# A change to a kernel

A Trainium2 kernel in Tile for eight cores. Each change is traced through the code before it is run; then its result is given, and at the end why.

## The reference

~~~python
import numpy as np
import jax
import jax.numpy as jnp
def _softmax(x, axis=-1):
    return jax.nn.softmax(x, axis=axis)
def _gelu(x):
    return jax.nn.gelu(x, approximate=True)
def _silu(x):
    return jax.nn.silu(x)
def _sigmoid(x):
    return jax.nn.sigmoid(x)
def _layernorm(x, axis=-1, eps=1e-05):
    m = jnp.mean(x, axis=axis, keepdims=True)
    v = jnp.var(x, axis=axis, keepdims=True)
    return (x - m) / jnp.sqrt(v + eps)
def _scatter_add(tgt, idx, src, axis=0):
    return tgt.at[idx].add(src)
def _segment_sum(src, seg, n):
    return jax.ops.segment_sum(src, seg, n)
kernel_name = 'mk_seq_postln_d1_jaxref_r4_46268c'
def setup_float32(seed: int=0):
    np.random.seed(seed)
    _w = jnp.asarray
    def _L0_attn_setup():
        import jax, jax.numpy as jnp
        import numpy as np
        N_HEADS = 16
        def _alibi_causal_mask(T, n_heads, dtype):
            slopes = (1.0 / jnp.power(2.0, jnp.arange(1, n_heads + 1, dtype=dtype)))[:, None, None]
            idx = jnp.arange(T)
            rel = (idx[None, :] - idx[:, None]).astype(dtype)
            alibi = jnp.tril(rel)
            causal = jnp.where(idx[None, :] > idx[:, None], -jnp.inf, 0.0).astype(dtype)
            return (alibi + causal)[None, :, :] * slopes
        key = jax.random.key(0)
        ks = jax.random.split(key, 5)
        B, T, C = (2, 512, 256)
        scale = 0.02
        return {'x': jax.random.normal(ks[0], (B, T, C), dtype=jnp.float32), 'W_attn': jax.random.normal(ks[1], (C, 3 * C), dtype=jnp.float32) * scale, 'b_attn': jax.random.normal(ks[2], (3 * C,), dtype=jnp.float32) * scale, 'W_proj': jax.random.normal(ks[3], (C, C), dtype=jnp.float32) * scale, 'b_proj': jax.random.normal(ks[4], (C,), dtype=jnp.float32) * scale}
    _L0_attn_in = _L0_attn_setup()
    def _L0_ffn_setup():
        import jax, jax.numpy as jnp
        import numpy as np
        D_IN, D_HID = (256, 1024)
        def _ternary(key, shape):
            return jax.random.randint(key, shape, -1, 2).astype(jnp.float32)
        def _tlin(x, w, s):
            return jnp.einsum('bsi,oi->bso', x, w) * s
        key = jax.random.key(0)
        ks = jax.random.split(key, 12)
        inv = lambda fan: 1.0 / np.sqrt(fan).astype(np.float32)
        return {'x': jax.random.normal(ks[0], (4, 512, D_IN), dtype=jnp.float32), 'w1_w': _ternary(ks[1], (D_HID, D_IN)), 'w1_s': jax.random.uniform(ks[2], (D_HID,), dtype=jnp.float32) * inv(D_IN), 'w2_w': _ternary(ks[3], (D_HID, D_IN)), 'w2_s': jax.random.uniform(ks[4], (D_HID,), dtype=jnp.float32) * inv(D_IN), 'h1_w': _ternary(ks[5], (D_HID, D_HID)), 'h1_s': jax.random.uniform(ks[6], (D_HID,), dtype=jnp.float32) * inv(D_HID), 'h2_w': _ternary(ks[7], (D_HID, D_HID)), 'h2_s': jax.random.uniform(ks[8], (D_HID,), dtype=jnp.float32) * inv(D_HID), 'w3_w': _ternary(ks[9], (D_IN, D_HID)), 'w3_s': jax.random.uniform(ks[10], (D_IN,), dtype=jnp.float32) * inv(D_HID)}
    _L0_ffn_in = _L0_ffn_setup()
    _d = {'L0_attn_x': _L0_attn_in['x'], 'L0_attn_W_attn': _L0_attn_in['W_attn'], 'L0_attn_b_attn': _L0_attn_in['b_attn'], 'L0_attn_W_proj': _L0_attn_in['W_proj'], 'L0_attn_b_proj': _L0_attn_in['b_proj'], 'L0_ffn_w1_w': _L0_ffn_in['w1_w'], 'L0_ffn_w1_s': _L0_ffn_in['w1_s'], 'L0_ffn_w2_w': _L0_ffn_in['w2_w'], 'L0_ffn_w2_s': _L0_ffn_in['w2_s'], 'L0_ffn_h1_w': _L0_ffn_in['h1_w'], 'L0_ffn_h1_s': _L0_ffn_in['h1_s'], 'L0_ffn_h2_w': _L0_ffn_in['h2_w'], 'L0_ffn_h2_s': _L0_ffn_in['h2_s'], 'L0_ffn_w3_w': _L0_ffn_in['w3_w'], 'L0_ffn_w3_s': _L0_ffn_in['w3_s']}
    _x0 = _d['L0_attn_x']
    _d['L0_attn_x'] = jax.random.normal(jax.random.fold_in(jax.random.key(0), 1), (1, 4096, 256), dtype=_x0.dtype)
    del _x0
    return _d
def reference_float32(L0_attn_x, L0_attn_W_attn, L0_attn_b_attn, L0_attn_W_proj, L0_attn_b_proj, L0_ffn_w1_w, L0_ffn_w1_s, L0_ffn_w2_w, L0_ffn_w2_s, L0_ffn_h1_w, L0_ffn_h1_s, L0_ffn_h2_w, L0_ffn_h2_s, L0_ffn_w3_w, L0_ffn_w3_s):
    def _L0_attn_ref(x, W_attn, b_attn, W_proj, b_proj):
        import jax, jax.numpy as jnp
        import numpy as np
        N_HEADS = 16
        def _alibi_causal_mask(T, n_heads, dtype):
            slopes = (1.0 / jnp.power(2.0, jnp.arange(1, n_heads + 1, dtype=dtype)))[:, None, None]
            idx = jnp.arange(T)
            rel = (idx[None, :] - idx[:, None]).astype(dtype)
            alibi = jnp.tril(rel)
            causal = jnp.where(idx[None, :] > idx[:, None], -jnp.inf, 0.0).astype(dtype)
            return (alibi + causal)[None, :, :] * slopes
        B, T, C = x.shape
        H = N_HEADS
        D = C // H
        qkv = x @ W_attn + b_attn
        q, k, v = jnp.split(qkv, 3, axis=-1)
        q = q.reshape(B, T, H, D).transpose(0, 2, 1, 3)
        k = k.reshape(B, T, H, D).transpose(0, 2, 1, 3)
        v = v.reshape(B, T, H, D).transpose(0, 2, 1, 3)
        att = jnp.einsum('bhtd,bhsd->bhts', q, k) / jnp.sqrt(jnp.asarray(D, x.dtype))
        att = att + _alibi_causal_mask(T, H, x.dtype)[None]
        att = jax.nn.softmax(att, axis=-1)
        y = jnp.einsum('bhts,bhsd->bhtd', att, v)
        y = y.transpose(0, 2, 1, 3).reshape(B, T, C)
        return y @ W_proj + b_proj
    def _L0_ffn_ref(x, w1_w, w1_s, w2_w, w2_s, h1_w, h1_s, h2_w, h2_s, w3_w, w3_s):
        import jax, jax.numpy as jnp
        import numpy as np
        D_IN, D_HID = (256, 1024)
        def _ternary(key, shape):
            return jax.random.randint(key, shape, -1, 2).astype(jnp.float32)
        def _tlin(x, w, s):
            return jnp.einsum('bsi,oi->bso', x, w) * s
        h = jax.nn.silu(_tlin(x, w1_w, w1_s)) * _tlin(x, w2_w, w2_s)
        h = jax.nn.gelu(_tlin(h, h1_w, h1_s), approximate=False)
        h = jax.nn.gelu(_tlin(h, h2_w, h2_s), approximate=False)
        return _tlin(h, w3_w, w3_s)
    x = L0_attn_x
    x = _layernorm(x + _L0_attn_ref(x, L0_attn_W_attn, L0_attn_b_attn, L0_attn_W_proj, L0_attn_b_proj), axis=-1)
    x = _layernorm(x + _L0_ffn_ref(x, L0_ffn_w1_w, L0_ffn_w1_s, L0_ffn_w2_w, L0_ffn_w2_s, L0_ffn_h1_w, L0_ffn_h1_s, L0_ffn_h2_w, L0_ffn_h2_s, L0_ffn_w3_w, L0_ffn_w3_s), axis=-1)
    return x
_drawn_inputs = setup_float32
def setup_float32(seed=0):
    import zlib
    import numpy as np
    out = dict(_drawn_inputs(seed))
    spreads = {}
    factors = {'L0_attn_W_attn': 3.072,
     'L0_attn_b_attn': 7.598,
     'L0_attn_W_proj': 2.872,
     'L0_attn_b_proj': 2.899,
     'L0_ffn_w1_w': 8.0,
     'L0_ffn_w1_s': 8.0,
     'L0_ffn_w2_w': 8.0,
     'L0_ffn_w2_s': 8.0,
     'L0_ffn_h1_w': 8.0,
     'L0_ffn_h1_s': 8.0,
     'L0_ffn_h2_w': 8.0,
     'L0_ffn_h2_s': 8.0,
     'L0_ffn_w3_w': 8.0,
     'L0_ffn_w3_s': 8.0}
    for name, (base, spread) in spreads.items():
        noise = np.random.default_rng([zlib.crc32(name.encode()), seed]).standard_normal(out[name].shape)
        drawn = base * np.exp(spread * noise) if base else spread * noise
        out[name] = jnp.asarray(drawn.astype(out[name].dtype))
    for name, factor in factors.items():
        out[name] = (out[name] * factor).astype(out[name].dtype)
    return out
def setup_inputs():
    return {k: jnp.asarray(v).astype(jnp.bfloat16) for k, v in setup_float32(0).items()}
def reference(**inputs):
    out = reference_float32(**{k: v.astype(jnp.float32) for k, v in inputs.items()})
    return jax.tree.map(lambda v: v.astype(jnp.bfloat16), out)
~~~

## The kernel

This version passes the check below. Lines that stand in the diff are not repeated here, as marked.

~~~python
import ml_dtypes
import numpy as np
import concourse.bass as bass
import concourse.tile as tile
from concourse import mybir
BF = mybir.dt.bfloat16
F32 = mybir.dt.float32
ACT = mybir.ActivationFunctionType
ALU = mybir.AluOpType
T, C, H, D, HID = 4096, 256, 16, 16, 1024
NR = 8
# ... lines 12 to 88 stand in the diff
        tc.tile_pool(name="small", bufs=4) as small,
        tc.tile_pool(name="pp", bufs=3) as ppool,
        tc.tile_pool(name="sps", bufs=3, space=bass.MemoryType.PSUM) as sps,
        tc.tile_pool(name="accps", bufs=1, space=bass.MemoryType.PSUM) as accps,
# ... lines 93 to 109 stand in the diff
        QT = per.tile([128, 4, 512], BF, name="QT")
        V = per.tile([128, 32, 16, 18], BF, name="V")
        yT = per.tile([128, 4, 512], BF, name="yT")
        z32 = per.tile([128, 4, 256], F32, name="z32")
        zT = per.tile([128, 2, 512], BF, name="zT")
        w1T = per.tile([128, 2, HID], BF, name="w1T")
        w2T = per.tile([128, 2, HID], BF, name="w2T")
# ... lines 117 to 272 stand in the diff
            ve = small.tile([128, 1], F32, name="ve")
            rstd = small.tile([128, 1], F32, name="rstd")
            nc.vector.bn_stats(st[:], r)
            nc.vector.bn_aggr(mv[:], st[:])
            nc.vector.tensor_scalar(out=ve[:], in0=mv[:, 1:2], scalar1=1e-5, scalar2=None, op0=ALU.add)
            nc.gpsimd.tensor_tensor(out=rstd[:], in0=ve[:], in1=mhalf[:], op=ALU.pow)
            return mv, rstd
        def u_proj(c):
            def f():
                ps = genps.tile([128, 256], F32, name="psk", tag="gen")
                for g in range(4):
                    nc.tensor.matmul(
                        ps[:], lhsT=yT[:, g, 128 * c : 128 * c + 128], rhs=wp[:, g, :], start=(g == 0), stop=(g == 3)
                    )
                r = rot.tile([128, 256], F32, name="r1", tag="r1")
                nc.vector.tensor_tensor(out=r[:], in0=ps[:], in1=xown[:, c, :], op=ALU.add)
                mv, rstd = layernorm_stats(r[:])
                nc.vector.tensor_scalar(
                    out=z32[:, c, :], in0=r[:], scalar1=mv[:, 0:1], scalar2=rstd[:, 0:1], op0=ALU.subtract, op1=ALU.mult
                )
# ... lines 293 to 299 stand in the diff
                ps = genps.tile([128, 2, 128], BF, name="psx", tag="gen")
# ... lines 301 to 307 stand in the diff
            g2 = rot.tile([128, 8, 384], BF, name="g2", tag="fb", bufs=2)
            pre = rot.tile([128, 8, 384], F32, name="pre", tag="wn_h", bufs=1)
            units = []
            def ua(o):
                def f():
                    ps = sps.tile([128, 2, 512], F32, name="sc", tag="sc")
                    for q, w in ((0, w1T), (1, w2T)):
                        for k in range(2):
                            nc.tensor.matmul(
                                ps[:, q, 0:n], lhsT=w[:, k, 128 * o : 128 * o + 128], rhs=zT[:, k, t0 : t0 + n],
# ... lines 318 to 342 stand in the diff
                        for k in range(8):
                            nc.tensor.matmul(
# ... lines 345 to 352 stand in the diff
                    lo = 128 * c - t0
                    for k in range(8):
                        nc.tensor.matmul(ps[:], lhsT=g2[:, k, lo : lo + 128], rhs=w3T[:, k, :], start=(k == 0), stop=(k == 7))
                    r = rot.tile([128, 256], F32, name="r1", tag="r1")
                    nc.vector.tensor_tensor(out=r[:], in0=ps[:], in1=z32[:, c, :], op=ALU.add)
                    mv, rstd = layernorm_stats(r[:])
# ... lines 359 to 380 stand in the diff
            for g in range(4):
                ts = _tiles(c, g)
                for i, t in enumerate(ts):
                    seq.append((c, g, t, i == 0, i == len(ts) - 1))
        pt = {}
        accs = {}
# ... lines 387 to 421 stand in the diff
                    )
                    started.add(h)
            if last:
                ysb = rot.tile([128, 128], F32, name="ysb", tag="ysb")
                nc.vector.tensor_copy(ysb[:], acc[:, 128 * g : 128 * g + 128])
                den = rot.tile([128, 128], F32, name="den", tag="den")
                nc.vector.stream_shuffle(den[:], ysb[:], [16] * 32)
                rec = rot.tile([128, 128], F32, name="rec", tag="rec")
                nc.vector.reciprocal(rec[:], den[:])
                nc.vector.tensor_tensor(out=yT[:, g, 128 * c : 128 * c + 128], in0=ysb[:], in1=rec[:], op=ALU.mult)
                if g == 3:
                    bg[:0] = [u_proj(c), u_zT(c)]
        started = set()
        acc = accps.tile([128, 512], F32, name="acc")
# ... lines 436 to 477 stand in the diff
            while j < n:
                for q in (j + 1, j + 2):
# ... lines 480 to 488 stand in the diff
                        pv(q)
                        if seq[q][4] and seq[q][1] == 3 and seq[q][0] == 2:
# ... lines 491 to 506 stand in the diff
                every[:], res[:].rearrange("p b c -> p (b c)"), remote_sem=recv, repeat="R p f -> S p R f"
            )
            cc.wait_inc(recv, 16, acquire=[every[:]])
        ov = out.rearrange("o (b u r) c -> u (o b) r c", b=4, u=128, r=8)
        ev = every[:].rearrange("p r (b c) -> p b r c", b=4)
        for b in range(4):
            (nc.sync if b % 2 else nc.scalar).dma_start(out=ov[:, b], in_=ev[:, b])
~~~

## The check

Each version is built for the chip and then run in the instruction-level simulator with its race detector on. The run must end, and the outputs must be finite and agree with the reference within bounds. A version can fail by a data race, a semaphore race, a deadlock, NaN or inf, wrong values, a read of memory that it has not written, or a refusal by the build. The simulator fills memory that was never written with NaN and refuses most reads of bytes that still belong to an earlier tile. Tile gives a tile its slot at its first write; tiles of one tag take their slots in the order in which the code first writes them, while other ready work may be reordered; a deadlock over slots is found when the kernel is built.

## Change 1, to the kernel above

~~~diff
--- before.py
+++ after.py
@@ -12,77 +12,90 @@
 NEG = -30000.0
 def input_shard_spec() -> dict[str, tuple]:
     return {}
-def _np_bf(a):
-    return np.asarray(a, dtype=np.float32).astype(ml_dtypes.bfloat16)
 def _consts():
-    ident = np.eye(128)
-    onehot = np.zeros((128, 16))
-    for s in range(4):
-        onehot[32 * s + np.arange(16), np.arange(16)] = 1
-    mask = np.zeros((NR, 128, 128))
-    p = np.arange(128)
+    mask = np.zeros((NR, 128, 16))
+    p = np.arange(128)[:, None]
     for r in range(NR):
-        for s in range(4):
-            for w in range(16):
-                mask[r, 32 * s + w, :] = np.where(p > 8 * w + r, NEG, 0.0)
+        mask[r] = np.where(p > 8 * np.arange(16)[None, :] + r, 0.0, 1.0)
     j = np.arange(512)
-    posk = np.stack([(j >> 4) << 4, j & 15, np.ones(512)])
-    posq = np.zeros((NR, 3, 512))
-    u = np.arange(512)
-    for r in range(NR):
-        i = 8 * u + r
-        posq[r] = np.stack([(i >> 4) << 4, i & 15, np.ones(512)])
-    ek = np.zeros((3, 8, 4, 128))
-    eq = np.zeros((3, 4, 128))
+    i0 = 8 * np.arange(512)
+    augk = np.zeros((128, 4, 512))
+    augq = np.zeros((128, 4, 512))
+    kc = np.zeros((128, 8, 4))
+    qc = np.zeros((NR, 128, 4))
     for g in range(4):
         for s in range(4):
             slope = 2.0 ** -(4 * g + s + 1)
             b = 32 * s + 16
-            ek[0, :, g, b] = slope
-            ek[2, :, g, b] = slope * 512 * np.arange(8)
-            ek[1, :, g, b + 1] = slope
-            ek[2, :, g, b + 2] = 1
-            ek[2, :, g, b + 3] = 1
-            eq[2, g, b] = 4
-            eq[2, g, b + 1] = 4
-            eq[0, g, b + 2] = -4 * slope
-            eq[1, g, b + 3] = -4 * slope
-    return dict(ident=ident, onehot=onehot, mask=mask, posk=posk, posq=posq, ek=ek, eq=eq)
-def _segments(c, h):
-    segs = []
-    for t in range(8):
-        segs.append((8 * c + t, 16 * t, 128, True))
-    full = [(kb, 0, 128, False) for kb in range(8 * c)]
-    return full + segs
-def _banks(c, h):
+            augk[b, g] = slope * ((j >> 4) << 4)
+            kc[b, :, g] = slope * 512 * np.arange(8)
+            augk[b + 1, g] = slope * (j & 15)
+            augk[b + 2 : b + 4, g] = 1
+            augq[b : b + 2, g] = 1
+            augq[b + 2, g] = -slope * ((i0 >> 4) << 4)
+            augq[b + 3, g] = -slope * (i0 & 15)
+            qc[:, b + 3, g] = -slope * np.arange(NR)
+    f32 = dict(kc=kc.astype(np.float32), qc=qc.astype(np.float32))
+    bf = dict(ident=np.eye(128), mask=mask, augk=augk, augq=augq)
+    bf = {k: np.asarray(v, dtype=np.float32).astype(ml_dtypes.bfloat16) for k, v in bf.items()}
+    return bf | f32
+WIN = [None] * 16
+def _head_banks(c, h):
+    w = WIN[h]
+    items = []
+    for kb in range(8 * c + 8):
+        a = max(0, 16 * (kb - 8 * c))
+        b = 128 if w is None else min(128, 16 * (kb - 8 * c) + 16 + w // 8)
+        if b > a:
+            items.append((kb, a, b))
+    wide = [x for x in items if x[0] < 8 * c]
+    diag = {kb - 8 * c: (kb, a, b) for kb, a, b in items if kb >= 8 * c}
+    order = (0, 1, 7, 2, 6, 3, 5, 4) if w is None else range(8)
     banks, cur, n = [], [], 0
-    for kb, a, b, diag in _segments(c, h):
-        while a < b:
-            if n == 512:
-                banks.append((h, cur, n))
-                cur, n = [], 0
-            w = min(b - a, 512 - n)
-            cur.append((kb, a, a + w, diag, n))
-            n += w
-            a += w
-            diag = False
-    if n:
-        banks.append((h, cur, n))
-    return banks
+    for kb, a, b in wide + [diag[t] for t in order]:
+        if n + b - a > 512:
+            banks.append((h, cur, n))
+            cur, n = [], 0
+        cur.append((kb, a, b, n))
+        n += b - a
+    banks.append((h, cur, n))
+    return [(h, segs, n, [o for kb, a, b, o in segs if kb >= 8 * c]) for h, segs, n in banks]
+def _runs(offs):
+    offs = sorted(offs)
+    runs = []
+    while offs:
+        best = [offs[0]]
+        for o in offs[1:]:
+            st = o - offs[0]
+            r = [offs[0]]
+            while r[-1] + st in offs:
+                r.append(r[-1] + st)
+            if len(r) > len(best):
+                best = r
+        runs.append((best[0], best[1] - best[0] if len(best) > 1 else 16, len(best)))
+        offs = [o for o in offs if o not in best]
+    return runs
 def _tiles(c, g):
-    per = [_banks(c, 4 * g + s) for s in range(4)]
+    per = [_head_banks(c, 4 * g + s) for s in range(4)]
     order = []
     for k in range(max(map(len, per))):
         for s in range(4):
             if k < len(per[s]):
                 order.append(per[s][k])
-    order.sort(key=lambda b: b[2] != 512)
+    order.sort(key=lambda b: -b[2])
     return [order[i : i + 2] for i in range(0, len(order), 2)]
 def kernel(tc: tile.TileContext, ins: dict, outs: list) -> None:
     nc = tc.nc
+    def bass_strided(p, bi, nb, o, st, ct):
+        if o + st * ct <= 512:
+            v = p[:, bi : bi + nb, o : o + st * ct]
+            return v.rearrange("p b (k s) -> p b k s", s=st)[:, :, :, 0:16]
+        lo = 512 - st * ct
+        v = p[:, bi : bi + nb, lo:512]
+        return v.rearrange("p b (k s) -> p b k s", s=st)[:, :, :, o - lo : o - lo + 16]
     x = ins["L0_attn_x"]
     out = outs[0]
-    cst = {k: nc.inline_tensor(_np_bf(v), name="cst_" + k) for k, v in _consts().items()}
+    cst = {k: nc.inline_tensor(v, name="cst_" + k) for k, v in _consts().items()}
     with (
         tc.tile_pool(name="per", bufs=1) as per,
         tc.tile_pool(name="rot", bufs=2) as rot,
@@ -93,17 +106,20 @@
         tc.tile_pool(name="genps", bufs=1, space=bass.MemoryType.PSUM) as genps,
     ):
         ident = per.tile([128, 128], BF, name="ident")
-        onehot = per.tile([128, 16], BF, name="onehot")
-        mask = per.tile([128, 128], BF, name="mask")
-        posk = per.tile([128, 512], BF, name="posk")
-        posq = per.tile([128, 512], BF, name="posq")
-        ek = per.tile([128, 8, 4, 128], BF, name="ek")
-        eq = per.tile([128, 4, 128], BF, name="eq")
+        mask = per.tile([128, 16], BF, name="mask")
+        augk = per.tile([128, 4, 512], BF, name="augk")
+        augq = per.tile([128, 4, 512], BF, name="augq")
+        kct = per.tile([128, 8, 4], F32, name="kct")
+        qct = per.tile([128, 4], F32, name="qct")
+        kc = per.tile([128, 8, 4], F32, name="kc")
+        qc = per.tile([128, 4], F32, name="qc")
+        bcol = per.tile([128, 12], BF, name="bcol")
+        bprow = per.tile([1, 256], BF, name="bprow")
+        cprow = per.tile([1, 256], BF, name="cprow")
         wa = per.tile([128, 2, 768], BF, name="wa")
         wq = per.tile([128, 2, 16, 32], BF, name="wq")
         wk = per.tile([128, 2, 16, 32], BF, name="wk")
         wp = per.tile([128, 4, 256], BF, name="wp")
-        bvb = per.tile([128, 256], BF, name="bvb")
         xown = per.tile([128, 4, 256], BF, name="xown")
         xownT = per.tile([128, 2, 512], BF, name="xownT")
         KT = per.tile([128, 4, T], BF, name="KT")
@@ -117,156 +133,133 @@
         h1T = per.tile([128, 8, HID], BF, name="h1T")
         h2T = per.tile([128, 8, HID], BF, name="h2T")
         w3T = per.tile([128, 8, C], BF, name="w3T")
+        ws = per.tile([128, 4, 8], BF, name="ws")
+        wsf = per.tile([128, 3, 8], F32, name="wsf")
+        s3b = per.tile([128, 256], BF, name="s3b")
         res = per.tile([128, 4, 256], BF, name="res")
-        eps = per.tile([128, 1], F32, name="eps")
         mhalf = per.tile([128, 1], F32, name="mhalf")
         pid = nc.sync.partition_id()
-        xnat = []
-        for ch in range(4):
-            xn = rot.tile([128, 8, 256], BF, name="xn", tag="xn")
-            xnat.append(xn)
+        xs = x.rearrange("o t c -> (o t) c")
+        xTs = {}
+        def load_xT(sc):
+            xTs[sc] = rot.tile([128, 2, 512], BF, name="xT", tag="xT", bufs=8)
+            nc.sync.dma_start_transpose(out=xTs[sc][:], in_=xs[512 * sc : 512 * sc + 512, :])
         wattn = ins["L0_attn_W_attn"]
-        def load_x(ch, eng, halves=2):
-            xv = x.rearrange("o (k p) c -> p (o k) c", p=128)
-            hw = 8 // halves
-            for q in range(halves):
-                eng.dma_start(
-                    out=xnat[ch][:, q * hw : q * hw + hw, :],
-                    in_=xv[:, 8 * ch + q * hw : 8 * ch + q * hw + hw, :],
-                )
-        load_x(0, nc.sync)
+        battn = ins["L0_attn_b_attn"]
         nc.scalar.dma_start(out=wa[:], in_=wattn.rearrange("(k p) n -> p k n", p=128))
-        nc.scalar.dma_start(out=ident[:], in_=cst["ident"][:, :])
+        load_xT(0)
         xr = x.rearrange("o (b u r) c -> (o r) u b c", b=4, u=128, r=8)
         nc.sync.dma_start(out=xown[:], in_=xr[bass.ds(pid, 1)].rearrange("o u b c -> (o u) b c"))
-        nc.gpsimd.memset(posk[:], 0.0)
-        nc.gpsimd.memset(posq[:], 0.0)
-        nc.vector.memset(ek[:], 0.0)
-        nc.gpsimd.memset(eq[:], 0.0)
+        nc.scalar.dma_start(out=augk[:, 0:2], in_=cst["augk"][:, 0:2, :])
+        load_xT(1)
+        nc.scalar.dma_start(out=kct[:], in_=cst["kc"][:, :, :])
+        nc.scalar.dma_start(out=augq[:], in_=cst["augq"][:, :, :])
+        nc.sync.dma_start(out=qct[:], in_=cst["qc"][bass.ds(pid, 1)].rearrange("o p c -> (o p) c"))
+        nc.sync.dma_start(out=mask[:], in_=cst["mask"][bass.ds(pid, 1)].rearrange("o p c -> (o p) c"))
+        nc.scalar.dma_start(out=augk[:, 2:4], in_=cst["augk"][:, 2:4, :])
+        nc.scalar.dma_start(out=ident[:], in_=cst["ident"][:, :])
+        nc.vector.memset(wk[:], 0.0)
         nc.vector.memset(wq[:], 0.0)
-        nc.vector.memset(wk[:], 0.0)
+        nc.vector.memset(bcol[:], 0.0)
+        bview = battn.rearrange("(t g s d) -> s d (t g)", t=3, g=4, s=4)
+        for s in range(4):
+            nc.gpsimd.dma_start(out=bcol[32 * s : 32 * s + 16, :], in_=bview[s])
+        nc.gpsimd.memset(V[:, :, :, 16:17], 1.0)
         nc.gpsimd.memset(wp[:], 0.0)
-        nc.vector.memset(eps[:], 1e-5)
         nc.vector.memset(mhalf[:], -0.5)
-        nc.scalar.dma_start(out=posk[0:3, :], in_=cst["posk"][:, :])
-        nc.scalar.dma_start(out=ek[0:3], in_=cst["ek"][:, :, :, :])
-        nc.scalar.dma_start(out=eq[0:3], in_=cst["eq"][:, :, :])
-        nc.sync.dma_start(out=posq[0:3, :], in_=cst["posq"][bass.ds(pid, 1)].rearrange("o p c -> (o p) c"))
-        nc.sync.dma_start(out=mask[:], in_=cst["mask"][bass.ds(pid, 1)].rearrange("o p c -> (o p) c"))
-        nc.scalar.dma_start(out=onehot[:], in_=cst["onehot"][:, :])
-        battn = ins["L0_attn_b_attn"]
-        nc.gpsimd.dma_start(
-            out=eq[2:3].rearrange("o g (s d) -> o (g s) d", s=4)[:, :, 0:16],
-            in_=battn[0:256].rearrange("(o h d) -> o h d", o=1, d=16),
-        )
+        wav = wa[:].rearrange("p k (t h d) -> p k t h d", t=3, d=16)
+        for k in range(2):
+            nc.vector.tensor_copy(wk[:, k, :, 0:16], wav[:, k, 1])
+        for k in range(2):
+            nc.vector.tensor_scalar(out=wq[:, k, :, 0:16], in0=wav[:, k, 0], scalar1=0.25, scalar2=None, op0=ALU.mult)
         for sc in range(8):
-            nc.gpsimd.dma_start(
-                out=ek[2:3, sc].rearrange("o g (s d) -> o (g s) d", s=4)[:, :, 0:16],
-                in_=battn[256:512].rearrange("(o h d) -> o h d", o=1, d=16),
-            )
-        nc.gpsimd.dma_start(out=bvb[:], in_=battn[512:768].rearrange("(o n) -> o n", o=1).partition_broadcast(128) if False else battn[512:768].rearrange("(o n) -> o n", o=1).to_broadcast([128, 256]))
+            nc.vector.tensor_tensor(out=kc[:, sc, :], in0=kct[:, sc, :], in1=bcol[:, 4:8], op=ALU.add)
+        nc.vector.scalar_tensor_tensor(out=qc[:], in0=bcol[:, 0:4], scalar=0.25, in1=qct[:], op0=ALU.mult, op1=ALU.add)
         wproj = ins["L0_attn_W_proj"].rearrange("(g s d) n -> s d g n", g=4, s=4)
         for s in range(4):
             nc.gpsimd.dma_start(out=wp[32 * s : 32 * s + 16], in_=wproj[s])
-        nc.gpsimd.dma_start(out=wp[16:17, 0, :], in_=ins["L0_attn_b_proj"].rearrange("(o n) -> o n", o=1))
-        for ch in range(4):
-            nc.gpsimd.memset(V[:, 8 * ch : 8 * ch + 8], 0.0)
-            nc.gpsimd.memset(V[:, 8 * ch : 8 * ch + 8, :, 16:17], 1.0)
-        wav = wa[:].rearrange("p k (t h d) -> p k t h d", t=3, d=16)
-        for k in range(2):
-            nc.vector.tensor_copy(wk[:, k, :, 0:16], wav[:, k, 1])
-            nc.vector.tensor_copy(wq[:, k, :, 0:16], wav[:, k, 0])
-        wn = {}
-        for nm, key, nt, wd in (("w1", "w1", 8, 256), ("w2", "w2", 8, 256), ("h1", "h1", 8, 1024), ("h2", "h2", 8, 1024), ("w3", "w3", 2, 1024)):
-            wn[nm] = rot.tile([128, nt, wd], BF, name="wn_" + nm, tag="wn_h" if wd == 1024 and nt == 8 else "wn_s", bufs=1 if wd == 1024 and nt == 8 else 3)
-            wn[nm + "s"] = small.tile([128, nt], BF, name="ws_" + nm, tag="ws", bufs=5)
-            wn[nm + "f"] = small.tile([128, nt], F32, name="wf_" + nm, tag="wf", bufs=5)
-        def load_w(nm):
-            nc.sync.dma_start(out=wn[nm][:], in_=ins["L0_ffn_%s_w" % nm].rearrange("(t p) i -> p t i", p=128))
-            nc.sync.dma_start(out=wn[nm + "s"][:], in_=ins["L0_ffn_%s_s" % nm].rearrange("(t p) -> p t", p=128))
-        def scale_w(nm):
-            nt = 2 if nm == "w3" else 8
-            nc.vector.tensor_scalar(
-                out=wn[nm + "f"][:], in0=wn[nm + "s"][:], scalar1=0.5 if nm == "w2" else 1.0, scalar2=None, op0=ALU.mult
-            )
-            for t in range(nt):
-                nc.gpsimd.tensor_scalar(
-                    out=wn[nm][:, t, :], in0=wn[nm][:, t, :], scalar1=wn[nm + "f"][:, t : t + 1], scalar2=1.0,
-                    op0=ALU.mult, op1=ALU.mult,
-                )
-        xTs = {}
-        def u_xT(sc):
+        nc.gpsimd.dma_start(out=bprow[:], in_=ins["L0_attn_b_proj"].rearrange("(o n) -> o n", o=1))
+        for q, nm in enumerate(("w1", "w2", "h1", "h2")):
+            nc.gpsimd.dma_start(out=ws[:, q, :], in_=ins["L0_ffn_%s_s" % nm].rearrange("(t p) -> p t", p=128))
+        nc.gpsimd.dma_start(
+            out=s3b[:], in_=ins["L0_ffn_w3_s"].rearrange("(o n) -> o n", o=1).to_broadcast([128, 256])
+        )
+        xownr = x.rearrange("o (q r) c -> (o r) q c", r=8)
+        nc.sync.dma_start_transpose(out=xownT[:], in_=xownr[bass.ds(pid, 1)].rearrange("o q c -> (o q) c"))
+        for sc in range(2, 8):
+            load_xT(sc)
+        for nm, dst in (("w1", w1T), ("w2", w2T), ("h1", h1T), ("h2", h2T), ("w3", w3T)):
+            wsrc = ins["L0_ffn_%s_w" % nm]
+            rows = wsrc.shape[0]
+            st = 512 if rows > 512 else rows
+            for q in range(0, rows, st):
+                nc.sync.dma_start_transpose(out=dst[:, :, q : q + st], in_=wsrc[q : q + st, :])
+        wkv = wk[:].rearrange("p k h d -> p k (h d)")
+        wqv = wq[:].rearrange("p k h d -> p k (h d)")
+        def u_K(sc, gp):
             def f():
-                ch, hf = divmod(sc, 2)
-                ps = genps.tile([128, 2, 512], BF, name="psx", tag="gen")
-                for k in range(2):
-                    for b in range(4):
-                        nc.tensor.transpose(
-                            ps[:, k, 128 * b : 128 * b + 128], xnat[ch][:, 4 * hf + b, 128 * k : 128 * k + 128], ident[:]
-                        )
-                xTs[sc] = rot.tile([128, 2, 512], BF, name="xT", tag="xT", bufs=2)
-                nc.vector.tensor_copy(xTs[sc][:], ps[:])
-            return f
-        def u_K(sc, g):
-            def f():
-                ps = genps.tile([128, 512], F32, name="psk", tag="gen")
-                wkv = wk[:].rearrange("p k h d -> p k (h d)")
-                for k in range(2):
-                    nc.tensor.matmul(
-                        ps[:], lhsT=wkv[:, k, 128 * g : 128 * g + 128], rhs=xTs[sc][:, k, :],
-                        start=(k == 0), stop=False,
-                    )
-                nc.tensor.matmul(ps[:], lhsT=ek[:, sc, g, :], rhs=posk[:], start=False, stop=True)
-                nc.vector.tensor_copy(KT[:, g, 512 * sc : 512 * sc + 512], ps[:])
-            return f
-        def u_V(kb2):
-            def f():
-                ps = genps.tile([128, 2, 256], F32, name="psv", tag="gen")
-                for b in range(2):
+                ps = sps.tile([128, 2, 512], F32, name="sc", tag="sc")
+                for q in range(2):
+                    g = 2 * gp + q
                     for k in range(2):
                         nc.tensor.matmul(
-                            ps[:, b, :], lhsT=xTs[kb2 // 4][:, k, 128 * ((kb2 + b) % 4) : 128 * ((kb2 + b) % 4) + 128], rhs=wa[:, k, 512:768],
+                            ps[:, q, :], lhsT=wkv[:, k, 128 * g : 128 * g + 128], rhs=xTs[sc][:, k, :],
                             start=(k == 0), stop=(k == 1),
                         )
-                for b in range(2):
-                    nc.vector.tensor_tensor(
-                        out=V[:, kb2 + b, :, 0:16], in0=ps[:, b].rearrange("p (h d) -> p h d", d=16),
-                        in1=bvb[:].rearrange("p (h d) -> p h d", d=16), op=ALU.add,
-                    )
-            return f
-        def u_xownT():
-            ps = genps.tile([128, 2, 512], BF, name="psx", tag="gen")
-            for k in range(2):
+                for q in range(2):
+                    g = 2 * gp + q
+                    nc.vector.scalar_tensor_tensor(
+                        out=KT[:, g, 512 * sc : 512 * sc + 512], in0=ps[:, q, :], scalar=kc[:, sc, g : g + 1],
+                        in1=augk[:, g, :], op0=ALU.add, op1=ALU.add,
+                    )
+            return 0.86, f
+        def u_V(sc, on_act=False):
+            def f():
+                ps = sps.tile([128, 4, 256], F32, name="scv", tag="sc")
                 for b in range(4):
-                    nc.tensor.transpose(ps[:, k, 128 * b : 128 * b + 128], xown[:, b, 128 * k : 128 * k + 128], ident[:])
-            nc.vector.tensor_copy(xownT[:], ps[:])
-        def u_Q(g):
+                    for k in range(2):
+                        nc.tensor.matmul(
+                            ps[:, b, :], lhsT=xTs[sc][:, k, 128 * b : 128 * b + 128], rhs=wa[:, k, 512:768],
+                            start=(k == 0), stop=(k == 1),
+                        )
+                dst = V[:, 4 * sc : 4 * sc + 4, :, 0:16]
+                src = ps[:].rearrange("p b (h d) -> p b h d", d=16)
+                if on_act:
+                    nc.scalar.copy(out=dst, in_=src)
+                else:
+                    nc.vector.tensor_copy(dst, src)
+            return 0.86, f
+        def u_Q(gp):
             def f():
-                ps = genps.tile([128, 512], F32, name="psk", tag="gen")
-                wqv = wq[:].rearrange("p k h d -> p k (h d)")
-                for k in range(2):
-                    nc.tensor.matmul(
-                        ps[:], lhsT=wqv[:, k, 128 * g : 128 * g + 128], rhs=xownT[:, k, :], start=(k == 0), stop=False
-                    )
-                nc.tensor.matmul(ps[:], lhsT=eq[:, g, :], rhs=posq[:], start=False, stop=True)
-                nc.vector.tensor_scalar(out=QT[:, g, :], in0=ps[:], scalar1=0.25, scalar2=None, op0=ALU.mult)
-            return f
-        def u_wT(nm, dst, it, o0):
-            def f():
-                nt = min(8, 2 if nm == "w3" else 8)
-                ps = genps.tile([128, 8, 128], BF, name="psx", tag="gen")
-                if nm == "w3":
-                    for a in range(4):
-                        for o in range(2):
-                            nc.tensor.transpose(
-                                ps[:, 2 * a + o, :], wn[nm][:, o, 128 * (it + a) : 128 * (it + a) + 128], ident[:]
-                            )
-                    nc.vector.tensor_copy(dst[:, it : it + 4, :].rearrange("p a c -> p (a c)"), ps[:].rearrange("p a c -> p (a c)"))
-                else:
-                    for o in range(8):
-                        nc.tensor.transpose(ps[:, o, :], wn[nm][:, o, 128 * it : 128 * it + 128], ident[:])
-                    nc.vector.tensor_copy(dst[:, it, :], ps[:].rearrange("p a c -> p (a c)"))
-            return f
+                ps = sps.tile([128, 2, 512], F32, name="sc", tag="sc")
+                for q in range(2):
+                    g = 2 * gp + q
+                    for k in range(2):
+                        nc.tensor.matmul(
+                            ps[:, q, :], lhsT=wqv[:, k, 128 * g : 128 * g + 128], rhs=xownT[:, k, :],
+                            start=(k == 0), stop=(k == 1),
+                        )
+                for q in range(2):
+                    g = 2 * gp + q
+                    nc.vector.scalar_tensor_tensor(
+                        out=QT[:, g, :], in0=ps[:, q, :], scalar=qc[:, g : g + 1], in1=augq[:, g, :],
+                        op0=ALU.add, op1=ALU.add,
+                    )
+            return 0.86, f
+        def u_consts():
+            ps = genps.tile([128, 256], F32, name="psk", tag="gen")
+            for g in range(4):
+                nc.tensor.matmul(ps[0:1, :], lhsT=bcol[:, 8 + g : 9 + g], rhs=wp[:, g, :], start=(g == 0), stop=(g == 3))
+            nc.vector.tensor_tensor(out=cprow[:], in0=ps[0:1, :], in1=bprow[:], op=ALU.add)
+            nc.gpsimd.dma_start(out=wp[16:17, 0, :], in_=cprow[:])
+            nc.vector.tensor_scalar(out=s1h[:], in0=ws[:, 0, :], scalar1=0.5, scalar2=None, op0=ALU.mult)
+            nc.vector.scalar_tensor_tensor(
+                out=wsf[:, 0, :], in0=ws[:, 0, :], scalar=0.5, in1=ws[:, 1, :], op0=ALU.mult, op1=ALU.mult
+            )
+            nc.vector.tensor_copy(wsf[:, 1:3, :], ws[:, 2:4, :])
+            for k in range(8):
+                nc.vector.tensor_tensor(out=w3T[:, k, :], in0=w3T[:, k, :], in1=s3b[:], op=ALU.mult)
+        s1h = per.tile([128, 8], F32, name="s1h")
         def layernorm_stats(r):
             st = small.tile([128, 6], F32, name="st")
             mv = small.tile([128, 2], F32, name="mv")
@@ -293,7 +286,7 @@
                 zb = rot.tile([128, 256], BF, name="zb", tag="zb")
                 nc.vector.tensor_copy(zb[:], z32[:, c, :])
                 zbs[c] = zb
-            return f
+            return 0.45, f
         zbs = {}
         def u_zT(c):
             def f():
@@ -301,7 +294,7 @@
                 for k in range(2):
                     nc.tensor.transpose(ps[:, k, :], zbs[c][:, 128 * k : 128 * k + 128], ident[:])
                 nc.vector.tensor_copy(zT[:, :, 128 * c : 128 * c + 128], ps[:])
-            return f
+            return 0.2, f
         def ffn_units(t0, n, tailmode):
             hb = rot.tile([128, 8, 384], BF, name="hb", tag="fb", bufs=2)
             g1 = rot.tile([128, 8, 384], BF, name="g1", tag="fb", bufs=2)
@@ -318,25 +311,30 @@
                                 start=(k == 0), stop=(k == 1),
                             )
                     th = rot.tile([128, 384], F32, name="th", tag="th")
-                    nc.scalar.activation(th[:, :n], ps[:, 0, 0:n], ACT.Tanh, scale=0.5)
+                    nc.scalar.activation(th[:, :n], ps[:, 0, 0:n], ACT.Tanh, scale=s1h[:, o : o + 1])
                     a = rot.tile([128, 384], F32, name="a", tag="a")
                     nc.vector.scalar_tensor_tensor(
                         out=a[:, :n], in0=th[:, :n], scalar=1.0, in1=ps[:, 0, 0:n], op0=ALU.add, op1=ALU.mult
                     )
-                    nc.vector.tensor_tensor(out=hb[:, o, :n], in0=a[:, :n], in1=ps[:, 1, 0:n], op=ALU.mult)
-                return f
-            def ub(w, src, dst, o):
+                    nc.vector.scalar_tensor_tensor(
+                        out=hb[:, o, :n], in0=a[:, :n], scalar=wsf[:, 0, o : o + 1], in1=ps[:, 1, 0:n],
+                        op0=ALU.mult, op1=ALU.mult,
+                    )
+                return 4 * n / 2400.0 + 0.02, f
+            def ub(li, w, src, dst, o):
                 def f():
                     ps = genps.tile([128, 512], F32, name="psk", tag="gen")
                     for k in range(8):
                         nc.tensor.matmul(
                             ps[:, 0:n], lhsT=w[:, k, 128 * o : 128 * o + 128], rhs=src[:, k, :n], start=(k == 0), stop=(k == 7)
                         )
-                    nc.vector.tensor_copy(pre[:, o, :n], ps[:, 0:n])
+                    nc.vector.tensor_scalar(
+                        out=pre[:, o, :n], in0=ps[:, 0:n], scalar1=wsf[:, li, o : o + 1], scalar2=None, op0=ALU.mult
+                    )
                     if o == 7:
                         nc.scalar.activation(dst[:, :, :n], pre[:, :, :n], ACT.Gelu)
-                return f
-            def ub_tail(w, src, dst, o4):
+                return 8 * n / 2400.0 + 0.04, f
+            def ub_tail(li, w, src, dst, o4):
                 def f():
                     ps = sps.tile([128, 4, 128], F32, name="sct", tag="sc")
                     for o in range(4):
@@ -345,8 +343,11 @@
                                 ps[:, o, :], lhsT=w[:, k, 128 * (o4 + o) : 128 * (o4 + o) + 128], rhs=src[:, k, :n],
                                 start=(k == 0), stop=(k == 7),
                             )
-                    nc.scalar.activation(dst[:, o4 : o4 + 4, :n], ps[:], ACT.Gelu)
-                return f
+                    for o in range(4):
+                        nc.scalar.activation(
+                            dst[:, o4 + o, :n], ps[:, o, :], ACT.Gelu, scale=wsf[:, li, o4 + o : o4 + o + 1]
+                        )
+                return 1.8, f
             def uc(c):
                 def f():
                     ps = genps.tile([128, 256], F32, name="psk", tag="gen")
@@ -359,22 +360,20 @@
                     nc.vector.tensor_scalar(
                         out=res[:, c, :], in0=r[:], scalar1=mv[:, 0:1], scalar2=rstd[:, 0:1], op0=ALU.subtract, op1=ALU.mult
                     )
-                return f
+                return 0.9, f
             units += [ua(o) for o in range(8)]
             if tailmode:
-                units += [ub_tail(h1T, hb, g1, o) for o in (0, 4)]
-                units += [ub_tail(h2T, g1, g2, o) for o in (0, 4)]
+                units += [ub_tail(1, h1T, hb, g1, o) for o in (0, 4)]
+                units += [ub_tail(2, h2T, g1, g2, o) for o in (0, 4)]
             else:
-                units += [ub(h1T, hb, g1, o) for o in range(8)]
-                units += [ub(h2T, g1, g2, o) for o in range(8)]
+                units += [ub(1, h1T, hb, g1, o) for o in range(8)]
+                units += [ub(2, h2T, g1, g2, o) for o in range(8)]
             units += [uc(c) for c in range(t0 // 128, (t0 + n) // 128)]
             return units
         def kv_units(ch):
             us = []
             for sc in (2 * ch, 2 * ch + 1):
-                us.append(u_xT(sc))
-                us += [u_K(sc, g) for g in range(4)]
-                us += [u_V(4 * sc), u_V(4 * sc + 2)]
+                us += [u_K(sc, 0), u_K(sc, 1), u_V(sc)]
             return us
         seq = []
         for c in range(4):
@@ -387,35 +386,46 @@
         def qk(i):
             c, g, banks, _, _ = seq[i]
             ps = sps.tile([128, 2, 512], F32, name="sc", tag="sc")
-            for bi, (h, segs, n) in enumerate(banks):
+            for bi, (h, segs, n, _) in enumerate(banks):
                 s = 32 * (h % 4)
-                for kb, a, b, diag, off in segs:
+                for kb, a, b, off in segs:
                     nc.tensor.matmul(
                         ps[:, bi, off : off + b - a], lhsT=KT[s : s + 32, g, 128 * kb : 128 * kb + 128],
-                        rhs=QT[s : s + 32, g, 128 * c + a : 128 * c + b], start=True, stop=not diag, tile_position=(s, 0),
+                        rhs=QT[s : s + 32, g, 128 * c + a : 128 * c + b], start=True, stop=True, tile_position=(s, 0),
                         skip_group_check=True,
                     )
-                    if diag:
-                        nc.tensor.matmul(
-                            ps[:, bi, off : off + 16], lhsT=mask[s : s + 32, :], rhs=onehot[s : s + 32, :],
-                            start=False, stop=True, tile_position=(s, 0), skip_group_check=True,
-                        )
             p = ppool.tile([128, 2, 512], BF, name="p", tag="p")
-            n0, n1 = banks[0][2], banks[1][2]
+            n0 = banks[0][2]
+            n1 = banks[1][2] if len(banks) > 1 else 0
             if n0 == n1:
                 nc.scalar.activation(p[:, :, 0:n0], ps[:, :, 0:n0], ACT.Exp)
+            elif n0 == 512 and n1:
+                pf, sf = p[:].rearrange("p b n -> p (b n)"), ps[:].rearrange("p b n -> p (b n)")
+                nc.scalar.activation(pf[:, 0 : n0 + n1], sf[:, 0 : n0 + n1], ACT.Exp)
             else:
                 nc.scalar.activation(p[:, 0, 0:n0], ps[:, 0, 0:n0], ACT.Exp)
-                nc.scalar.activation(p[:, 1, 0:n1], ps[:, 1, 0:n1], ACT.Exp)
+                if n1:
+                    nc.scalar.activation(p[:, 1, 0:n1], ps[:, 1, 0:n1], ACT.Exp)
+            same = len(banks) > 1 and banks[0][3] == banks[1][3]
+            for bi in (0,) if same else range(len(banks)):
+                nb = 2 if same else 1
+                for o, st, ct in _runs(banks[bi][3]):
+                    m = mask[:].unsqueeze(1).unsqueeze(1).to_broadcast([128, nb, ct, 16])
+                    pv_ = p[:, bi : bi + nb, o : o + 16] if ct == 1 else None
+                    if ct == 1:
+                        pv_ = p[:, bi : bi + nb, o : o + 16].unsqueeze(2)
+                    else:
+                        pv_ = bass_strided(p, bi, nb, o, st, ct)
+                    nc.gpsimd.tensor_tensor(out=pv_, in0=pv_, in1=m, op=ALU.mult)
             pt[i] = p
         def pv(i):
             c, g, banks, first, last = seq[i]
             if first:
                 started.clear()
             p = pt.pop(i)
-            for bi, (h, segs, n) in enumerate(banks):
+            for bi, (h, segs, n, _) in enumerate(banks):
                 s = 32 * (h % 4)
-                for kb, a, b, diag, off in segs:
+                for kb, a, b, off in segs:
                     nc.tensor.matmul(
                         acc[s : s + 17, 128 * g + a : 128 * g + b], lhsT=V[:, kb, h, 0:17], rhs=p[:, bi, off : off + b - a],
                         start=h not in started, stop=True, tile_position=(0, s), skip_group_check=True,
@@ -436,42 +446,21 @@
         nc.vector.memset(acc[:], 0.0)
         bg = []
         with tc.manual_schedule(engines={mybir.EngineType.PE, mybir.EngineType.Activation}):
-            for u in kv_units(0)[:7]:
-                u()
-            u_xownT()
-            for g in range(4):
-                u_Q(g)()
-            for u in kv_units(0)[7:]:
-                u()
-            load_x(1, nc.sync)
-            for nm in ("w1", "w2", "h1"):
-                load_w(nm)
-            load_x(2, nc.sync)
+            k00, k01, v0, k10, k11, v1 = kv_units(0)
+            for u in (k00, k10, u_Q(0)):
+                u[1]()
+            bg += [k01, k11, u_Q(1)]
+            early = list(bg)
+            qk0_then = (u_V(0, True), u_V(1, True))
             n = len(seq)
-            nt_chunk = {c: [i for i in range(n) if seq[i][0] == c] for c in range(4)}
-            wt = {1: [], 2: []}
-            for nm, dst in (("w1", w1T), ("w2", w2T)):
-                wt[1] += [u_wT(nm, dst, it, 0) for it in range(2)]
-            wt[1] += [u_wT("h1", h1T, it, 0) for it in range(8)]
-            wt[2] += [u_wT("h2", h2T, it, 0) for it in range(8)]
-            wt[2] += [u_wT("w3", w3T, it, 0) for it in (0, 4)]
             def start_chunk(c):
                 if c < 3:
                     bg.extend(kv_units(c + 1))
-                if c == 0:
-                    pass
                 if c == 1:
-                    for nm in ("w1", "w2", "h1"):
-                        scale_w(nm)
-                    load_x(3, nc.sync)
-                    load_w("h2")
-                    load_w("w3")
-                    bg.extend(wt[1])
-                if c == 2:
-                    scale_w("h2")
-                    scale_w("w3")
-                    bg.extend(wt[2])
+                    bg.append((0.3, u_consts))
             qk(0)
+            for u in qk0_then:
+                u[1]()
             cur_chunk = 0
             start_chunk(0)
             j = 0
@@ -480,9 +469,11 @@
                     if q < n:
                         if seq[q][0] != cur_chunk:
                             while bg:
-                                bg.pop(0)()
+                                bg.pop(0)[1]()
                             cur_chunk = seq[q][0]
                             start_chunk(cur_chunk)
+                        while seq[q][:2] == (0, 2) and any(u in bg for u in early):
+                            bg.pop(0)[1]()
                         qk(q)
                 for q in (j, j + 1):
                     if q < n:
@@ -491,16 +482,17 @@
                             bg.extend(ffn_units(0, 384, False))
                 left = len([i for i in range(j + 2, n) if seq[i][0] == cur_chunk])
                 steps = max(1, (left + 1) // 2)
-                k = -(-len(bg) // steps)
-                for _ in range(k):
-                    if bg:
-                        bg.pop(0)()
+                budget = max(0.5, sum(u[0] for u in bg) / steps)
+                while bg and budget > 0.2:
+                    cst_, f = bg.pop(0)
+                    budget -= cst_
+                    f()
                 j += 2
             while bg:
-                bg.pop(0)()
+                bg.pop(0)[1]()
             for u in ffn_units(384, 128, True):
-                u()
-        every = rot.tile([128, 8, 1024], BF, name="every", tag="wn_h", bufs=1)
+                u[1]()
+        every = rot.tile([128, 8, 1024], BF, name="every", tag="every", bufs=1)
         with tc.collective(replica_groups=[list(range(8))], shared_outs=[every[:]], sems=1) as cc:
             (recv,) = cc.sems
             cc.remote_dma_broadcast_einops(
~~~

### Trace

1. Hunks in order.
   - `_consts`: 0/1 mask [8,128,16], full-height `augk`/`augq`, F32 `kc`/`qc`.
   - `_head_banks`, `_runs`, `_tiles`: new packing of score banks.
   - Tiles: `augk`, `augq`, `kc`, `qc`, `bcol`, `bprow`, `cprow`, `ws`, `wsf`, `s3b` come in. `onehot`, `posk`, `ek`, `bvb`, `eps` go.
   - Loads: x, xown and the FFN weights arrive by `dma_start_transpose` on sync. The V memset shrinks to column 16. The direct DMA of `b_proj` into `wp[16:17, 0, :]` goes.
   - Units: `u_K`, `u_V`, `u_Q` move to tag "sc"; `u_consts` is new; every unit becomes (cost, f).
   - FFN: scales move into the evacuations.
   - `qk`: mask matmul replaced by a gpsimd multiply on `p`.
   - Schedule: `early`, `qk0_then`, `u_consts` queued in `start_chunk(1)`, popping by budget. `every` gets its own tag.

2. Packing, chunk c=0. Segment widths are 128,112,96,80,64,48,32,16. Order (0,1,7,2,6,3,5,4) gives offsets 0,128,240,256,352,384,464, ending at 512; then 64 alone in a second bank. For c>0 the wide part is 1024c columns, exactly 2c full banks. So each g of chunk 0 has four banks of 512 and four of 64: four tiles, and chunk 0 is tiles 0 to 15. Paired banks always have equal n, so the single Exp over `p[:, :, 0:n0]` covers both.

3. Does the mask hit the right columns? `_runs` on the seven offsets gives (0,128,4) and (240,112,3). The first view is 0:512. The second has 240+336=576>512, so lo=176 and the slice starts at 64: columns 240, 352, 464, each 16 wide. The 64 bank takes ct=1. A query 128kb+8w+r drops keys p>8w+r, and the mask is 0 there. Before masking a future key may carry +0.5·127 in the exponent, about e^63, finite in bf16; times 0 gives 0. Operands are SBUF, legal for GpSimd.

4. Are the padding rows sound? `wk` and `wq` are zeroed before their copies; `bcol` is zeroed before its four DMAs; `augk`, `augq`, `kct`, `qct` are loaded over all 128 rows. KT row 32s+16 becomes slope·(512sc + 16·(j>>4)), the next slope·(j&15), then 1 and 1. QT holds 1, 1, -slope·hi and -slope·(lo+r). The sum is the ALiBi term. The evacuations have one PSUM tensor input, which the Trainium skill's PSUM page allows for VectorE.

5. V: column 17 is no longer written. `pv` reads `V[:, kb, h, 0:17]`, column 16 is set to 1.0 and 0:16 come from `u_V`. No unwritten byte is read.

6. PSUM: sps 3×2 banks, accps 1, genps 1, total 8, unchanged. `u_K`, `u_V` and `u_Q` tiles are 4096 bytes per partition, as is "sc". Each is filled and evacuated inside its own unit, so no slot is held by later work. The xT tag has 8 slots for 8 first writes.

7. Early units: g=2 of chunk 0 needs `k01`, `k11`, `u_Q(1)`. The line `while seq[q][:2] == (0, 2) and any(u in bg for u in early)` runs them before that `qk`. `u_V(0)`, `u_V(1)` run before the first `pv`. Closed.

8. SBUF growth: xT +12 KiB, `every` on its own 16 KiB with wn_h falling from 16 to 12 KiB, new aug tiles 8 KiB; against that xn −8, wn_s −12, ek −8, and smaller removals. The net is small.

9. FFN scales: silu becomes tanh(0.5·s1·u), (1+th)·u, times 0.5·s1·s2·v, matching `s1h` and `wsf[:, 0]`. `wsf[:, 1:3]` holds the h1, h2 scales, and w3T is multiplied by `s3b`. All are written in `u_consts`. `ffn_units` is appended at the end of chunk 2, and `while bg: bg.pop(0)[1]()` empties the list on entering chunk 2. So those precede their readers.

10. Who writes the projection bias before `u_proj(0)` reads it? Algebraically the move is right: softmax weights sum to 1, so bv passes as bv·W_proj. `cprow` sums that with `bprow`, and `wp[16:17, 0, :]` meets the yT row 16, which is den/den=1. The only remaining writers of that row are `nc.gpsimd.memset(wp[:], 0.0)` and `nc.gpsimd.dma_start(out=wp[16:17, 0, :], in_=cprow[:])` inside `u_consts`.

11. Order by hand. At j=14 the loop takes q=15, then q=16. Tile 16 is chunk 1, so bg is drained, and `start_chunk(1)` makes bg = [six kv units, `u_consts`]. Then `qk(16)`; then pv(14) and pv(15). Tile 15 is last with g==3 and c==0, so `bg[:0] = [u_proj(c), u_zT(c)]` puts `u_proj(0)` at the very front. No pop happens between those points. The budget loop then runs `bg.pop(0)`: `u_proj(0)` first, with `u_consts` still last, behind `u_zT(0)` and six kv units.

12. Could dependency tracking rescue it? The matmul `rhs=wp[:, g, :]` is traced before the DMA into wp, so the DMA is the later writer and must wait for the read. The read sees the memset's zero: finite, written, ordered. So there is no race and no NaN, only a missing bias.

13. Size. b_proj has deviation 0.02·2.899≈0.058. bv·W_proj is about 0.152·0.0574·16≈0.14. Together about 0.15 is absent from r, against x of deviation 1, for chunk 0: 128 of each core's 512 tokens. The layernorm does not remove a per-column vector, and the error enters `z32` and `zT`, hence the whole FFN. Chunks 1 to 3 are correct, because the drain before chunk 2 runs `u_consts`.

14. The remaining risk is the transposing DMA with a `bass.ds(pid, 1)` source. It is 2-byte, into SBUF and on sync, as the Trainium skill's DMA page requires, and all transposes share one issuing engine. Nothing printed shows a refusal. The certain fault is step 11: the first quarter of tokens is projected without its bias row. The forecast is wrong values, with the unstated tolerance as the main doubt.

Verdict before the run: it gives wrong values (chance of passing: 10 in 100).

### Result

The version gave wrong values.

~~~text
AssertionError: relative error 9.907928e-02 > 2e-2
assert 0.09907927804117013 < 0.02
~~~

## Trying a fix

Step 11, with steps 10 and 12, already finds it: `u_proj(0)` runs ahead of `u_consts`, and the missing bias gives 9.907928e-02 against 2e-2. `u_consts` must precede `u_proj(0)`; queueing it in `start_chunk(0)` uses the existing drain.

~~~diff
--- before.py
+++ after.py
@@ -457,5 +457,5 @@
                 if c < 3:
                     bg.extend(kv_units(c + 1))
-                if c == 1:
+                if c == 0:
                     bg.append((0.3, u_consts))
             qk(0)
~~~

The drain before `start_chunk(1)` now runs `u_consts`, so the DMA into `wp[16:17, 0, :]` is an earlier writer for `u_proj(0)`. Its matmuls read only `bcol` and `wp`, both written earlier, and no unit of chunk 0 competes for the slot of tag "gen". The `w3T` multiplies move earlier and wait only for loads. About 0.15 missing over a quarter of the tokens explains the size, though a smaller error could remain hidden. Chance of passing: 88 in 100.

The patched version passed the check.

The pass confirms the cause, though not each other hunk alone; the patched version was not run on a chip. The patch cures the fault and gives up only the later place of `u_consts`, with its `w3T` multiplies. The forecast's "The drain before `start_chunk(1)` now runs `u_consts`" and the cause's "existing drain" are false: the budget loop pops it at `j` = 12, and the drain is only a backstop.

## Why change 1 failed

Tile orders accesses as they are traced, so a late write to a row is ordered after the read, and no race is reported. The front insertion `bg[:0] = [u_proj(c), u_zT(c)]` stands in the passing kernel too; there the direct DMA of `b_proj` and the `bvb` add preceded it. The failing program itself reads zero, so a chip would compute wrong values too (not run).

The trace in hindsight. The forecast was right. Step 11 decided it, with steps 10 and 12 naming the remaining writers and why tracking cannot help. The numbers recount: 16 tiles in chunk 0, offsets 0, 128, 240, 256, 352, 384, 464, and 0.152·0.0574·16≈0.14.

Step 1 is false in "x, xown and the FFN weights arrive by `dma_start_transpose`": `xown` still arrives by `nc.sync.dma_start(out=xown[:]`; the transposed tile is `xownT`. Nothing later depends on it. Its "scales move into the evacuations" is too wide: the w3 scale goes onto the weight `w3T`, as step 9 says. Step 13 gives a false reason in "the drain before chunk 2 runs `u_consts`": with at least 0.5 of budget a step, the budget loop pops it at `j` = 28, well before that drain. Its conclusion, that chunks 1 to 3 get their bias, stands. Step 7 gives a false reason in the same way: the budget loop pops `k01` and `k11` at `j` = 0 and `u_Q(1)` at `j` = 2, so the `early` line finds nothing left to run before tile 8. Its conclusion, that they precede the `qk` of g=2, stands.

The result settles step 14's doubt about tolerance. The pass of the patched version settles, for the build and simulator, step 14's doubt about the transposing DMA.

To carry over. When a one-time load becomes a unit in a work queue, run the queue by hand, front insertions included, and confirm that it is traced before its first reader; Tile orders accesses as traced and will order a late write after the read without complaint.
